# A change to a kernel

A Trainium2 kernel in raw Bass. Each change is traced through the code before it is run; then its result is given, and at the end why.

## The inputs

From the reference program:

~~~python
kernel_name = 'mk_audio_tower_d1_tok_audfeat512_r4_8caf32'
~~~

The reference program's inputs, by name, type and shape:

~~~text
x: float32 [16, 375, 64]
L0_tok_kernel: float32 [9, 64, 128]
L0_tok_bias: float32 [128]
L0_attn_Wq: float32 [128, 128]
L0_attn_bq: float32 [128]
L0_attn_Wk: float32 [128, 128]
L0_attn_bk: float32 [128]
L0_attn_Wo: float32 [128, 128]
L0_attn_bo: float32 [128]
L0_attn_gamma: float32 [128]
L0_attn_beta: float32 [128]
L0_ffn_Wq: float32 [512, 128]
L0_ffn_bq: float32 [512]
L0_ffn_ln_g: float32 [64]
L0_ffn_ln_b: float32 [64]
L0_ffn_keys0: float32 [64, 32]
L0_ffn_keys1: float32 [64, 32]
L0_ffn_expert_down: float32 [4096, 128]
L0_ffn_expert_up: float32 [4096, 128]
~~~

## The kernel

This version passes the check below. Parts that the changes do not touch are left out, as marked.

~~~python
import numpy as np
import concourse.bass as bass
from concourse import mybir
from concourse.alu_op_type import AluOpType as ALU
from contextlib import ExitStack
B, L, C = 16, 375, 64
TAPS, D = 9, 128
T = L - TAPS + 1
NT = 124
OFF = [0, 122, T - NT]
FIRST = [0, 2, OFF[1] + NT - OFF[2]]
KEYS = [OFF[1], OFF[2] - OFF[1], NT]
RADII = [24 // 2, 168 // 2, 180 // 2]
XT = L // 3
H, QD, HALF, PK, TOP = 8, 64, 32, 64, 16
CELLS = [(a, c) for a in range(TOP) for c in range(TOP) if (a + 1) * (c + 1) <= TOP]
NC = len(CELLS)
PAIRS = H // 2
# ... lines 19 to 26 left out
SCORE_SCALE = 1.0 / float(np.sqrt(np.float32(D)))
# ... lines 28 to 52 left out
def build(nc, x, tok_kernel, tok_bias, wq, bq, wk, bk, wo, bo, gamma, beta, fwq, fbq, lng, lnb,
# ... lines 54 to 58 left out
    with ctx:
        def sb(name, shape, dt=f32):
            return ctx.enter_context(nc.sbuf_tensor(name, shape, dt))
        def sem(name):
            return ctx.enter_context(nc.semaphore(name))
        def col(v):
            return v.rearrange("(p a) -> p a", a=1)
# ... lines 66 to 70 left out
        id16 = sb("id16", [128, 128], f16)
# ... lines 72 to 80 stand in the diff
        power = sb("power", [128, 2, 16])
# ... lines 82 to 85 left out
        vecs = sb("vecs", [128, 4 * D + 2 * QD])
        tokb, bob, gam, bet = (vecs[0:NT, i * D:(i + 1) * D] for i in range(4))
# ... lines 88 to 96 stand in the diff
        wgk = sb("wgk", [D, PAIRS, 4 * PK])
        bias_row = sb("bias_row", [1, H * QD])
        bias96 = sb("bias96", [96, 3 * H * QD], bf16)
        bias9T = sb("bias9T", [128, PAIRS, H + 1])
# ... lines 101 to 149 left out
        hn = sb("hn", [NT, 3, D])
# ... lines 151 to 160 stand in the diff
        scores = [sb(f"scores{p}", [NT, H, 2, PK]) for p in range(2)]
# ... lines 162 to 191 left out
        bias9, bias9k = bias_parts3[0][:, 0:H * QD], bias_parts3[0][:, H * QD:3 * H * QD]
        banks3 = ctx.enter_context(nc.psum_tensor("banks3", [128, 3 * 512], f32))
        bankA, bankB, bankC = (banks3[:, i * 512:(i + 1) * 512] for i in range(3))
# ... lines 195 to 200 stand in the diff
        ffn = bankM[0:NT, 512:512 + D]
        turn_in, conv_in, attn_in, ffn_in = (sem(f"{n}_in") for n in ("turn", "conv", "attn", "ffn"))
        zeroed = sem("zeroed")
# ... lines 204 to 210 stand in the diff
        x_turned = sem("x_turned")
# ... lines 212 to 250 left out
        q_done = sem("q_done")
# ... lines 252 to 262 stand in the diff
        vals_scaled = sem("vals_scaled")
# ... lines 264 to 288 left out
        def linker(eng, s, per, call):
            count = [0]
            def link(ins, wait=True):
                count[0] += 1
                assert count[0] <= per
                ins.then_inc(s, 1)
                if wait:
                    eng.wait_ge(s, per * call + count[0])
            return link
        def wait(eng, s, value):
            if not isinstance(value, int) or value > 0:
                eng.wait_ge(s, value)
# ... lines 301 to 308 left out
            def tile(self, t):
                return 3 * self.b + t
            def slot(self, t):
                return (self.par + t) % 2
        def do(step, c, *rest):
            if c.exists:
                step(c, *rest)
        def at(c, b):
            return isinstance(c.j, int) and c.b == b
        def at_most(value, top):
            return min(value, top) if isinstance(value, int) else value
        def high(v):
            return v.bitcast(bf16)[..., 1::2]
# ... lines 322 to 338 left out
        attn_loads += [(wq_sb[:, :], wq), (wk_sb[:, :], wk), (bq_sb[:, :], col(bq)), (bk_sb[:, :], col(bk)), (wo_sb[:, :], wo)]
        ffn_loads = [(fwq_in[:, :, :], fwq.rearrange("(k p) d -> p k d", p=128)), (fbq_row, row(fbq)),
# ... lines 341 to 346 stand in the diff
        @block.sync
        def _(sp):
            def load_x(c):
                b = c.b
                wait(sp, x_turned, b - 1)
                x_b, slot = batch(x, b), x_in[c.par]
                sp.dma_start(slot[:, :, 0, :], x_b[0:L, :].rearrange("(t p) c -> p t c", t=3)).then_inc(x_loaded[c.par], 16)
                sp.dma_start(slot[:, 0:2, 1, :], x_b[1:1 + 2 * XT, :].rearrange("(t p) c -> p t c", t=2)).then_inc(x_loaded[c.par], 16)
                sp.dma_start(slot[0:XT - 1, 2, 1, :], x_b[1 + 2 * XT:L, :]).then_inc(x_loaded[c.par], 16)
            def store(c, t):
# ... lines 357 to 359 left out
                sp.dma_start(batch(out, b)[OFF[t] + f:OFF[t] + NT, :], o_sb[f:NT, t, :]).then_inc(stored[t], 16)
            def start():
                sp.dma_start(id32[:, :], ident).then_inc(turn_in, 16)
                sp.wait_ge(setup_pool, 1)
                load_x(Batch(0, 0))
                for dst, src in attn_loads:
                    sp.dma_start(dst, src).then_inc(attn_in, 16)
                for dst, src in ffn_loads:
                    sp.dma_start(dst, src).then_inc(ffn_in, 16)
# ... lines 369 to 377 stand in the diff
                for r in range(3):
                    for i in range(3):
                        at = 32 * r + (H + 1) * i
                        sp.dma_start(bias_in[at:at + H + 1, :], bias_parts3[r]).then_inc(bias_sent, 16)
# ... lines 382 to 396 left out
        def _(pool):
# ... lines 398 to 417 left out
            def other_masks():
                pool.wait_ge(masks_ready, 1)
                for t in range(3):
                    for w in range(3):
                        lo, hi = band(t, w)
                        last = g.affine_select(out=masks[t, w][:, :], in_=masks[t, w][:, :], compare_op=ALU.is_ge, fill=NEG,
# ... lines 424 to 430 stand in the diff
                g.memset(std3[:, H:H + 1], 1.0)
                for j in range(SHIFTS):
                    last = g.memset(digit_bias[:, j:j + 1], -(EL - 1) / 2.0 / EL - VALUES * j)
                last.then_inc(setup_pool, 1)
                pool.wait_ge(setup_dve, 2)
                link = linker(pool, setup_key, 2, 0)
                link(g.tensor_scalar(key_n[:, :], key_n[:, :], 1.0e-24, None, ALU.max))
                link(g.tensor_tensor(key_n[:, :], key_n[:, :], power[0:PK, 0, 0:2], ALU.pow))
            def p1_windows(c):
                b = c.b
                link = linker(pool, sq_win_ready, 3, b)
# ... lines 442 to 446 left out
            def p1_norm(c):
                b = c.b
                link = linker(pool, wnorm_ready, 2, b)
# ... lines 450 to 471 left out
            def p1_sbias(c, t):
# ... lines 473 to 476 left out
            def p1_xb(c):
# ... lines 478 to 481 left out
            def p1_h(c):
                b = c.b
                link = linker(pool, h_ready, 3, b)
# ... lines 485 to 488 left out
                link(g.tensor_tensor(h[c.par][:, :, :], h[c.par][:, :, :], h0[:, :, :], ALU.add), wait=False)
            def q_std(c, t):
                n = c.tile(t)
# ... lines 492 to 503 stand in the diff
                wait(pool, vals_scaled, 2 * (n - 1))
                g.tensor_tensor(qscale[c.slot(t)][:, :, :].rearrange("p h s -> p (h s)"), nmx[:, :, :].rearrange("p h s -> p (h s)"),
# ... lines 506 to 537 left out
            def select(c, t):
# ... lines 539 to 542 left out
                g.tensor_tensor(wcell[:, 2, :, :], taken[:, :, :], ce[:, :, :], ALU.mult).then_inc(weights, 1)
                pool.wait_ge(exp_ready, n + 1)
                g.tensor_tensor(wsel[:, :, :], taken[:, :, :], cx[:, :, :], ALU.mult).then_inc(weights, 1)
            def normalise(c, t):
# ... lines 547 to 549 left out
                g.tensor_tensor(wn[:, :, :], wsel[:, :, :], wrec[:, :].unsqueeze(2).to_broadcast([NT, H, NC]), ALU.mult).then_inc(weights, 1)
                pool.wait_ge(whigh_ready, n + 1)
# ... lines 552 to 569 stand in the diff
                do(p1_norm, c + 2)
                do(rank_sums, c, 1, 1)
                do(rank_sums, c, 1, 2)
# ... lines 573 to 590 stand in the diff
        @block.scalar
        def _(act):
# ... lines 593 to 604 left out
            def copy_keys():
                act.wait_ge(setup_pe, 3)
                a.activation(wg_rows[:, :, :].rearrange("p k d -> p (k d)"), bankS[:, 0:PAIRS * D], ACT.Copy).then_inc(setup_act, 1)
                act.wait_ge(setup_pe, 4)
                a.activation(key_bd[:, :], bankQ[:, 0:4 * PK], ACT.Copy).then_inc(setup_act, 1)
                act.wait_ge(setup_pe, 5)
                a.activation(bias9T[:, :, :].rearrange("p k n -> p (k n)"), bankM[:, 0:PAIRS * (H + 1)], ACT.Copy).then_inc(setup_act, 1)
            def copy_products():
                act.wait_ge(setup_pe, 6)
# ... lines 614 to 619 stand in the diff
                act.wait_ge(bias_sent, 160)
                a.activation(bias96[:, :], high(bias_in), ACT.Copy).then_inc(setup_act, 1)
            def p1_xT(c):
# ... lines 623 to 626 left out
                a.activation(xT[:, :], bankA[:, 0:L], ACT.Copy).then_inc(xT_ready, 1)
# ... lines 628 to 694 left out
            def p1_axT(c, t):
# ... lines 696 to 705 left out
            def q_gelu(c, low):
# ... lines 707 to 711 left out
                for q in range(TG):
                    last = a.activation(into[:, :, q], of[:, :, q], ACT.Gelu, scale=own_sb[:, q:q + 1])
                last.then_inc(gelu_done, 1)
# ... lines 715 to 735 stand in the diff
                wait(act, ranked, 16 * (n - 1))
                a.activation(scores[c.slot(t)][:, :, :, :].rearrange("p h s e -> p (h s e)"), bankS[0:NT, :], ACT.Copy)\
                 .then_inc(scores_ready, 1)
            def index_floats(c, t):
# ... lines 740 to 742 left out
                a.activation(idxf[c.slot(t)][:, :, :, :], idx[c.slot(t)][:, :, :, :], ACT.Copy, scale=1.0 / WSCALE).then_inc(idxf_ready, 1)
            def cell_exp(c, t):
# ... lines 745 to 748 left out
            def best_exps(c, t):
# ... lines 750 to 752 left out
            def mark(c, t):
# ... lines 754 to 757 left out
            def weight_high(c, t):
# ... lines 759 to 761 left out
            def cells_T(c, t):
# ... lines 763 to 769 left out
            def merged_weights(c, t):
# ... lines 771 to 775 left out
                for j in range(SHIFTS):
                    last = a.activation(eh[:, j, :, :], merged[:, :, 2 * NT:3 * NT], ACT.Identity, bias=digit_bias[:, j:j + 1], scale=1.0 / EL)
                last.then_inc(high_ready, 1)
# ... lines 779 to 856 stand in the diff
# ... lines 857 to 859 left out
            def turn_weights():
# ... lines 861 to 863 left out
                last.then_inc(setup_pe, 1)
                e.transpose(bankM[:, 0:128], down_in[:, :], id32[:, :]).then_inc(setup_pe, 1)
            def key_products():
# ... lines 867 to 878 left out
                last.then_inc(setup_pe, 1)
                pe.wait_ge(setup_act, 5)
                for k in range(PAIRS):
                    last = e.matmul(bankS[:, k * 4 * PK:(k + 1) * 4 * PK], wg_rows[:, k, :], key_bd[:, :], start=True, stop=True)
                last.then_inc(setup_pe, 1)
# ... lines 884 to 889 stand in the diff
                pe.wait_ge(x_loaded[c.par], 48 * (c.j + 1))
# ... lines 891 to 894 left out
            def p1_conv(c):
# ... lines 896 to 904 left out
            def p1_sum_sq(c):
# ... lines 906 to 962 left out
            def p1_wo(c, t):
# ... lines 964 to 972 left out
# ... lines 973 to 979 stand in the diff
            def q_product(c, t):
# ... lines 981 to 1026 stand in the diff
                    part = bankS[0:NT, k * 512:(k + 1) * 512]
                    e.matmul(part, hnT[c.par][:, t, :], wgk[:, 2 * k:2 * k + 2, :].rearrange("p k n -> p (k n)"), start=True, stop=False)
                    last = e.matmul(part, std96T[:, :], bias96[:, (1 + k) * H * QD:(2 + k) * H * QD], start=False, stop=True)
                last.then_inc(scored, 1)
            def turn_cells(c, t):
# ... lines 1032 to 1035 left out
                for i in range(3 * PAIRS):
                    k, part = i // 3, i % 3
# ... lines 1038 to 1040 left out
            def merge_cells(c, t):
# ... lines 1042 to 1062 left out
            def experts_out(c, t):
                m = c.tile(t)
                pe.wait_ge(prod_ready, m + 1)
                for l in range(EL):
# ... lines 1067 to 1132 stand in the diff
            v = nc.vector
# ... lines 1134 to 1146 left out
            def key_norms():
                dve.wait_ge(ffn_in, FFN_LOADED)
                setup_link(v.tensor_tensor(key_sq[:, :, :], key_in[:, :, :], key_in[:, :, :], ALU.mult))
                setup_link(v.tensor_reduce(out=key_n[:, :], in_=key_sq[:, :, :], axis=X, op=ALU.add))
            def centred_weights():
                dve.wait_ge(setup_act, 2)
                for wt, mean in ((fwqT[:, :], fmean[:, :]), (fbq_row, bmean[:, :])):
                    w3 = wt.rearrange("p (h q) -> p h q", h=H)
                    setup_link(v.tensor_reduce(out=mean, in_=w3, axis=X, op=ALU.add))
                    setup_link(v.tensor_scalar(mean, mean, 1.0 / QD, None, ALU.mult))
                    setup_link(v.tensor_tensor(w3, w3, mean.unsqueeze(2).to_broadcast([w3.shape[0], H, QD]), ALU.subtract))
                dve.wait_ge(setup_act, 3)
                for q in range(TG):
                    last = v.tensor_copy(down_x[:, :, :, q], downT[:, :].rearrange("p (h l) -> p l h", l=EL))
                setup_link(last)
                gain, bias = (vecs[:, 4 * D + i * QD:4 * D + (i + 1) * QD] for i in range(2))
                setup_link(v.tensor_tensor(wgT[:, :].rearrange("p (h q) -> p h q", h=H), fwqT[:, :].rearrange("p (h q) -> p h q", h=H),
                                           gain.unsqueeze(1).to_broadcast([D, H, QD]), ALU.mult))
                setup_link(v.tensor_tensor(bias9[0:H, :].rearrange("p (h q) -> p h q", h=H), id32[0:H, 0:H].unsqueeze(2).to_broadcast([H, H, QD]),
                                           bias[0:H, :].unsqueeze(1).to_broadcast([H, H, QD]), ALU.mult))
                setup_link(v.tensor_tensor(bias_row[:, :].rearrange("p (h q) -> p h q", h=H), fbq_row.rearrange("p (h q) -> p h q", h=H),
# ... lines 1168 to 1181 stand in the diff
                        last = v.tensor_scalar(key_z[:, k, HALF * k:HALF * (k + 1)], key_in[:, s, :], key_n[:, s:s + 1], None, ALU.mult)
# ... lines 1183 to 1189 stand in the diff
            def p1_wsq(c):
# ... lines 1191 to 1194 left out
            def p1_tscale(c):
                b = c.b
                link = linker(dve, tscale_ready, 2, b)
# ... lines 1198 to 1201 left out
            def p1_stats(c, i):
# ... lines 1203 to 1227 left out
            def p1_smax(c, t):
# ... lines 1229 to 1234 left out
                for w in range(3):
                    lo, hi = band(t, w)
                    last = v.tensor_tensor_reduce(out=masked[w][:, 0:hi - lo], in0=bankA[0:NT, lo - lo2:hi - lo2], in1=masks[t, w][:, :],
                                                  scale=1.0, scalar=-3.0e38, op0=ALU.add, op1=ALU.max, accum_out=smax[:, w:w + 1])
                last.then_inc(smax_ready, 1)
            def p1_rden(c, t):
# ... lines 1241 to 1244 left out
            def p1_res(c):
# ... lines 1246 to 1249 left out
                v.tensor_tensor(res[:, :, :].rearrange("p t d -> p (t d)"), bankC[0:NT, D:4 * D],
# ... lines 1251 to 1260 stand in the diff
                base = 16 * n + 8 * half + 2 * step
                if half == 0 and step == 0:
                    dve.wait_ge(scores_ready, n + 1)
                    wait(dve, cells_ready, 3 * (n - 1))
                    wait(dve, idxf_ready, n - 1)
                for q in range(2):
                    heads = [(4 * half + 2 * q + i, s) for i in range(2) for s in range(2)]
                    if step > 0:
                        dve.wait_ge(ranked, base - 1 + q)
                    settled(dve, passed_dve)
                    best8 = slice(0, 8) if step < 2 else slice(8, 16)
                    for hd, s in heads:
                        if step % 2 == 0:
                            last = v.max(out=v_[:, hd, s, best8], in_=src[:, hd, s, :])
                        else:
                            last = v.max_index(out=i_[:, hd, s, best8], in_max=v_[:, hd, s, best8], in_values=src[:, hd, s, :])
                    if step == 1:
                        for hd, s in heads:
                            last = v.match_replace(out=src[:, hd, s, :], in_to_replace=v_[:, hd, s, best8], in_values=src[:, hd, s, :], imm_value=NEG)
                    last.then_inc(ranked, 1)
# ... lines 1281 to 1338 left out
            def sum_exps(c, t):
                n = c.tile(t)
                dve.wait_ge(best_exp_ready, n + 1)
                v.tensor_reduce(out=wsum[:, :], in_=best_exp[:, :, :], axis=X, op=ALU.add).then_inc(chosen, 1)
            def invert_sums(c, t):
                n = c.tile(t)
                wait(dve, weights, 4 * n)
# ... lines 1346 to 1363 stand in the diff
                do(rank, c + -1, 1, 1, 2)
# ... lines 1365 to 1449 stand in the diff
_INS = ["x", "L0_tok_kernel", "L0_tok_bias", "L0_attn_Wq", "L0_attn_bq", "L0_attn_Wk", "L0_attn_bk", "L0_attn_Wo", "L0_attn_bo",
        "L0_attn_gamma", "L0_attn_beta", "L0_ffn_Wq", "L0_ffn_bq", "L0_ffn_ln_g", "L0_ffn_ln_b", "L0_ffn_keys0", "L0_ffn_keys1",
        "L0_ffn_expert_down", "L0_ffn_expert_up"]
def kernel(**inputs):
# ... lines 1454 to 1456 left out
    arrays, args = {}, []
# ... lines 1458 to 1464 stand in the diff
    out = nc.dram_tensor("out_0", (B, T, D), mybir.dt.float32, kind="ExternalOutput").ap()
# ... lines 1466 to 1468 left out
~~~

## The check

Each version is built for the chip and then run in the instruction-level simulator with its race detector on. The run must end, and the outputs must be finite and agree with the reference within bounds. A version can fail by a data race, a semaphore race, a deadlock, NaN or inf, wrong values, a read of memory that it has not written, or a refusal by the build. The simulator fills memory that was never written with NaN and refuses most reads of bytes that still belong to an earlier tile.

## Change 1, to the kernel above

~~~diff
--- before.py
+++ after.py
@@ -72,9 +72,11 @@
         idb = sb("idb", [128, 128], bf16)
         merge_sb = sb("merge_sb", [2 * NC, 2 * SLOTS], f16)
         own_sb = sb("own_sb", [128, TG])
-        blocks_sb = sb("blocks_sb", [128, 6])
+        blocks_sb = sb("blocks_sb", [128, 7])
+        gain_col, bias_col = sb("gain_col", [128, 1]), sb("bias_col", [128, 1])
+        q_sum_w = sb("q_sum_w", [128, 10])
+        q_lin = sb("q_lin", [D, 20])
         ones = sb("ones", [128, 128])
-        ones3 = sb("ones3", [3, NT], bf16)
         third = sb("third", [128, 1])
         eps3, tiny3, minus_scale = sb("eps3", [NT, 3]), sb("tiny3", [NT, 3]), sb("minus_scale", [NT, 3])
         digit_bias = sb("digit_bias", [128, SHIFTS])
@@ -88,9 +90,6 @@
         fbq_row = fbq_in[:, :]
         fwq_in = sb("fwq_in", [128, 4, D])
         fwqT = sb("fwqT", [D, H * QD])
-        fbq3 = sb("fbq3", [3, H * QD], bf16)
-        fbq_part = sb("fbq_part", [1, 2, H * QD], bf16)
-        fbq_rest = sb("fbq_rest", [1, 2, H * QD])
         eps8, guard8 = sb("eps8", [NT, H]), sb("guard8", [NT, H])
         wgT = sb("wgT", [D, H * QD])
         wg_rows = sb("wg_rows", [128, PAIRS, D])
@@ -151,10 +150,13 @@
         hnT = [sb(f"hnT{p}", [D, 3, NT]) for p in range(2)]
         act_g = [sb(f"act_g{p}", [128, 3, NG, EL, TG]) for p in range(2)]
         sqT = sb("sqT", [128, PAIRS * NT])
+        half_sums = sb("half_sums", [NT, PAIRS, 8])
+        nlin = sb("nlin", [NT, H, 2])
         qvar = sb("qvar", [NT, H])
         std3 = sb("std3", [NT, 32])
         std96T = sb("std96T", [96, NT], bf16)
         qguard = sb("qguard", [NT, H])
+        nss = sb("nss", [NT, H, 2])
         nmx = sb("nmx", [NT, H, 2])
         qscale = [sb(f"qscale{p}", [NT, H, 2]) for p in range(2)]
         val_s = sb("val_s", [NT, H, 2, TOP])
@@ -195,6 +197,7 @@
         bankQ = ctx.enter_context(nc.psum_tensor("bankQ", [128, 512], f32))
         bankS = ctx.enter_context(nc.psum_tensor("bankS", [128, 1024], f32))
         bankM = ctx.enter_context(nc.psum_tensor("bankM", [128, 1024], f32))
+        q_sums_ps = bankQ[0:NT, 0:10 * PAIRS].rearrange("p (k c) -> p k c", c=10)
         wcT_ps = bankS[0:2 * NC, :].bitcast(f16).rearrange("p (k n) -> p k n", k=2)
         merged = bankM[:, :].rearrange("p (k n) -> p k n", k=2)
         coef = bankM[:, 0:NG * EL * TG].rearrange("p (g l t) -> p g l t", g=NG, l=EL)
@@ -204,7 +207,6 @@
         masks_ready = sem("masks_ready")
         setup_pool, setup_dve, setup_act, setup_pe = (sem(f"setup_{e}") for e in ("pool", "dve", "act", "pe"))
         passed_dve, passed_pool = sem("passed_dve"), sem("passed_pool")
-        setup_fbq, fbq_spread = sem("setup_fbq"), sem("fbq_spread")
         setup_key = sem("setup_key")
         setup_parts, bias_sent = sem("setup_parts"), sem("bias_sent")
         x_loaded = [sem(f"x_loaded{p}") for p in range(2)]
@@ -252,11 +254,11 @@
         squared = sem("squared")
         qsum_done = sem("qsum_done")
         qvar_ready = sem("qvar_ready")
-        squared2 = sem("squared2")
+        lin_done = sem("lin_done")
+        sums_ready = sem("sums_ready")
         std_ready = sem("std_ready")
         std_turned = sem("std_turned")
         stdT_ready = sem("stdT_ready")
-        q2_done = sem("q2_done")
         nss_ready = sem("nss_ready")
         nmx_ready = sem("nmx_ready")
         qscale_ready = sem("qscale_ready")
@@ -341,6 +343,8 @@
                      (vecs[:, 4 * D:4 * D + QD], every(lng)), (vecs[:, 4 * D + QD:4 * D + 2 * QD], every(lnb)),
                      (key_in[:, 0, :], keys0), (key_in[:, 1, :], keys1), (down_in[:, :], down[0:128, :]),
                      (own_sb[:, :], own), (blocks_sb[:, :], blocks), (merge_sb[:, :], merge)]
+        for i in range(2):
+            ffn_loads += [(gain_col[i * QD:(i + 1) * QD, :], col(lng)), (bias_col[i * QD:(i + 1) * QD, :], col(lnb))]
         for t in range(TG):
             ffn_loads.append((up_x[t:128:TG, :, :], up[0:128, :].rearrange("(h l) o -> h l o", l=EL)))
         ATTN_LOADED, FFN_LOADED = 16 * len(attn_loads), 16 * len(ffn_loads)
@@ -369,9 +373,6 @@
             def spread():
                 sp.wait_ge(setup_dve, 12)
                 sp.dma_start(bias9[H:H + 1, :], bias_row[:, :]).then_inc(bias_sent, 16)
-                sp.wait_ge(setup_fbq, 5)
-                for k in range(2):
-                    sp.dma_start(fbq3[1 + k:2 + k, :], fbq_part[0:1, k, :]).then_inc(fbq_spread, 16)
             def send_parts():
                 sp.wait_ge(setup_parts, 2)
                 sp.wait_ge(zeroed, 2)
@@ -424,7 +425,6 @@
                                                base=OFF[t] - lo + RADII[w], pattern=[[-1, hi - lo]], channel_multiplier=1)
                 last.then_inc(masks_ready, 1)
             def setup_ffn():
-                g.memset(ones3[:, :], 1.0)
                 g.memset(eps8[:, :], 1.0e-5)
                 g.memset(guard8[:, :], 1.0e-24)
                 g.memset(std3[:, H + 1:32], 0.0)
@@ -492,12 +492,24 @@
                 link = linker(pool, std_ready, 4, n)
                 pool.wait_ge(qvar_ready, n + 1)
                 wait(pool, std_turned, n)
+                wait(pool, nss_ready, 2 * n)
                 wait(pool, nmx_ready, n)
                 link(g.tensor_tensor(std3[:, 0:H], qvar[:, :], power[0:NT, 1, 0:H], ALU.pow))
                 for i in range(2):
                     part, rest = std3[:, i * (H + 1):(i + 1) * (H + 1)], std3[:, (i + 1) * (H + 1):(i + 2) * (H + 1)]
                     link(g.tensor_tensor(rest, part, high(part), ALU.subtract), wait=i == 0)
                 link(g.tensor_tensor(qguard[:, :], qvar[:, :], guard8[:, :], ALU.mult), wait=False)
+            def q_nss(c, t):
+                n = c.tile(t)
+                link = linker(pool, nss_ready, 2, n)
+                pool.wait_ge(sums_ready, n + 1)
+                pool.wait_ge(std_ready, 4 * n + 1)
+                wait(pool, nmx_ready, n)
+                by_pair = lambda v: v.rearrange("p (k h) s -> p k h s", h=2)
+                lin, squares = (half_sums[:, :, i:i + 4].rearrange("p k (h s) -> p k h s", s=2) for i in (4, 0))
+                std = std3[:, 0:H].rearrange("p (k h) -> p k h", h=2).unsqueeze(3).to_broadcast([NT, PAIRS, 2, 2])
+                link(g.tensor_tensor(by_pair(nlin[:, :, :]), lin, std, ALU.mult))
+                link(g.tensor_tensor(by_pair(nss[:, :, :]), by_pair(nlin[:, :, :]), squares, ALU.add), wait=False)
             def q_scale(c, t):
                 n = c.tile(t)
                 pool.wait_ge(nmx_ready, n + 1)
@@ -552,18 +564,16 @@
                 pool.wait_ge(weights, 4 * n + 3)
                 g.tensor_tensor(wcell[:, 1, :, :], wn[:, :, :], wcell[:, 0, :, :], ALU.subtract).then_inc(weights, 1)
             def body(c):
-                do(q_std, c, 1)
-                do(p1_xb, c + 1)
-                do(p1_sbias, c + 1, 2)
                 do(rank_sums, c, 0, 0)
                 do(rank_sums, c, 0, 1)
+                do(p1_windows, c + 2)
                 do(rank_sums, c, 0, 2)
                 do(q_scale, c, 1)
                 do(select, c, 0)
-                do(p1_windows, c + 2)
                 do(normalise, c, 0)
                 do(p1_rstd, c + 1, 1)
                 do(q_std, c, 2)
+                do(q_nss, c, 2)
                 do(p1_h, c + 1)
                 do(rank_sums, c, 1, 0)
                 do(p1_rstd, c + 1, 2)
@@ -573,18 +583,23 @@
                 do(p1_h0, c + 2)
                 do(q_std, c + 1, 0)
                 do(p1_rstd, c + 2, 0)
+                do(select, c, 1)
                 do(q_scale, c, 2)
-                do(select, c, 1)
+                if at(c, -2):
+                    other_masks()
+                    setup_ffn()
                 do(normalise, c, 1)
                 do(rank_sums, c, 2, 0)
                 do(rank_sums, c, 2, 1)
+                do(q_nss, c + 1, 0)
+                do(p1_sbias, c + 2, 0)
                 do(q_scale, c + 1, 0)
-                if at(c, -2):
-                    other_masks()
-                    setup_ffn()
+                do(p1_xb, c + 2)
                 do(rank_sums, c, 2, 2)
-                do(p1_sbias, c + 2, 0)
                 do(p1_sbias, c + 2, 1)
+                do(q_std, c + 1, 1)
+                do(q_nss, c + 1, 1)
+                do(p1_sbias, c + 2, 2)
                 do(select, c, 2)
                 do(normalise, c, 2)
             run(pool, start, body, lambda: None)
@@ -614,6 +629,9 @@
                 a.activation(wgk[:, :, :].rearrange("p k n -> p (k n)"), bankS[:, :], ACT.Copy).then_inc(setup_act, 1)
                 act.wait_ge(setup_pe, 7)
                 a.activation(bias9k, bankM[0:H + 1, 0:4 * PAIRS * PK], ACT.Copy).then_inc(setup_act, 1)
+                act.wait_ge(setup_pe, 8)
+                a.activation(q_lin[:, :], bankQ[:, 0:20], ACT.Copy).then_inc(setup_act, 1)
+                a.activation(bias9[:, 0:4 * PAIRS], bankQ[0:H + 1, 20:20 + 4 * PAIRS], ACT.Copy, scale=blocks_sb[0:H + 1, 6:7]).then_inc(setup_act, 1)
                 act.wait_ge(ffn_in, FFN_LOADED)
                 act.wait_ge(setup_pool, 3)
             def copy_parts():
@@ -715,21 +733,25 @@
             def q_squares(c, t):
                 n = c.tile(t)
                 act.wait_ge(q_done, n + 1)
-                a.activation(sqT[:, :], bankQ[:, 0:PAIRS * NT], ACT.Square, scale=QD ** -0.5).then_inc(squared, 1)
+                for k in range(PAIRS):
+                    last = a.activation(sqT[:, k * NT:(k + 1) * NT], bankQ[:, k * NT:(k + 1) * NT], ACT.Square, bias=q_lin[:, 16 + k:17 + k])
+                last.then_inc(squared, 1)
             def q_var(c, t):
                 n = c.tile(t)
                 act.wait_ge(qsum_done, n + 1)
                 wait(act, std_ready, 4 * n)
-                a.activation(qvar[:, :], bankQ[0:NT, 0:H], ACT.Identity, bias=eps8[:, 0:1]).then_inc(qvar_ready, 1)
+                a.activation(qvar[:, :].rearrange("p (k h) -> p k h", h=2), q_sums_ps[:, :, 0:2], ACT.Identity, bias=eps8[:, 0:1]).then_inc(qvar_ready, 1)
             def q_stdT(c, t):
                 n = c.tile(t)
                 act.wait_ge(std_turned, n + 1)
                 wait(act, scored, n)
-                a.activation(std96T[:, :], bankQ[0:96, 0:NT], ACT.Copy).then_inc(stdT_ready, 1)
-            def q_norms(c, t):
-                n = c.tile(t)
-                act.wait_ge(q2_done, n + 1)
-                a.activation(sqT[:, :], bankQ[:, 0:PAIRS * NT], ACT.Square).then_inc(squared2, 1)
+                wait(act, lin_done, n)
+                a.activation(std96T[:, :], bankQ[0:96, NT:2 * NT], ACT.Copy).then_inc(stdT_ready, 1)
+            def q_halves(c, t):
+                n = c.tile(t)
+                act.wait_ge(lin_done, n + 1)
+                wait(act, nss_ready, 2 * n)
+                a.activation(half_sums[:, :, :], q_sums_ps[:, :, 2:10], ACT.Copy).then_inc(sums_ready, 1)
             def q_scores(c, t):
                 n = c.tile(t)
                 act.wait_ge(scored, n + 1)
@@ -779,78 +801,78 @@
                 a.activation(expert[:, :, :], merged[:, :, 2 * NT:3 * NT], ACT.Copy).then_inc(high_ready, 1)
                 a.activation(wm[:, :, :, :].rearrange("p k s n -> p k (s n)"), merged[:, :, 0:2 * NT], ACT.Copy).then_inc(wm_ready, 1)
             def body(c):
-                do(q_squares, c, 1)
+                do(best_exps, c + -1, 2)
+                do(p1_probs, c + 1, 0)
+                do(p1_diag, c + 1, 0)
                 if not at(c, 0):
                     do(q_scores, c, 0)
+                do(cell_exp, c + -1, 2)
+                do(q_squares, c, 1)
+                do(q_var, c, 1)
                 do(mark, c + -1, 2)
-                do(p1_diag, c + 1, 0)
-                do(q_var, c, 1)
-                do(weight_high, c + -1, 2)
                 do(p1_probs, c + 1, 1)
                 do(p1_attnT, c + 1, 0)
+                do(p1_diag, c + 1, 1)
+                do(q_stdT, c, 1)
+                do(p1_xT, c + 2)
+                do(p1_axT, c + 1, 0)
+                do(weight_high, c + -1, 2)
+                do(p1_probs, c + 1, 2)
+                do(p1_attnT, c + 1, 1)
+                do(q_halves, c, 1)
                 do(cells_T, c + -1, 2)
-                do(p1_diag, c + 1, 1)
-                do(p1_axT, c + 1, 0)
-                do(q_stdT, c, 1)
-                do(p1_probs, c + 1, 2)
-                do(q_norms, c, 1)
-                do(p1_attnT, c + 1, 1)
+                do(p1_diag, c + 1, 2)
                 do(index_floats, c, 0)
+                do(p1_axT, c + 1, 1)
                 do(merged_weights, c + -1, 2)
+                do(best_exps, c, 0)
                 do(q_scores, c, 1)
-                do(p1_diag, c + 1, 2)
-                do(best_exps, c, 0)
+                do(mark, c, 0)
                 do(cell_exp, c, 0)
-                do(p1_axT, c + 1, 1)
-                do(mark, c, 0)
                 do(p1_attnT, c + 1, 2)
-                do(p1_xT, c + 2)
-                do(q_squares, c, 2)
                 do(p1_axT, c + 1, 2)
+                do(weight_high, c, 0)
                 if at(c, -1):
                     copy_keys()
-                do(weight_high, c, 0)
+                do(q_squares, c, 2)
                 do(q_var, c, 2)
                 do(p1_ln, c + 1, 1)
+                do(cells_T, c, 0)
                 if at(c, -1):
                     copy_products()
-                do(cells_T, c, 0)
                 do(p1_convT, c + 2)
                 do(q_stdT, c, 2)
                 do(merged_weights, c, 0)
-                do(q_norms, c, 2)
+                do(q_halves, c, 2)
                 do(p1_ln, c + 1, 2)
                 do(q_scores, c, 2)
+                do(index_floats, c, 1)
                 do(p1_hnT, c + 1)
-                do(index_floats, c, 1)
                 do(p1_tanh, c + 2)
                 do(q_squares, c + 1, 0)
                 do(q_var, c + 1, 0)
-                do(mark, c, 1)
                 if at(c, -1):
                     copy_parts()
                 if at(c, -2):
                     copy_weights()
-                do(q_stdT, c + 1, 0)
                 do(cell_exp, c, 1)
                 do(best_exps, c, 1)
+                do(mark, c, 1)
+                do(q_stdT, c + 1, 0)
                 do(p1_ln, c + 2, 0)
-                do(q_norms, c + 1, 0)
-                do(p1_xlT, c + 2)
+                do(q_halves, c + 1, 0)
                 do(weight_high, c, 1)
-                do(q_gelu, c + 1, 0)
-                do(p1_qk, c + 2)
-                do(q_gelu, c + 1, 1)
-                do(cells_T, c, 1)
                 if at(c, -1):
                     q_scores(c + 1, 0)
+                do(q_gelu, c + 1, 0)
+                do(p1_xlT, c + 2)
+                do(cells_T, c, 1)
+                do(q_gelu, c + 1, 1)
+                do(index_floats, c, 2)
+                do(p1_qk, c + 2)
                 do(q_gelu, c + 1, 2)
-                do(index_floats, c, 2)
                 do(merged_weights, c, 1)
                 do(q_gelu, c + 1, 3)
-                do(cell_exp, c, 2)
-                do(p1_probs, c + 2, 0)
-                do(best_exps, c, 2)
             run(act, start, body, lambda: None)
         @block.tensor
         def _(pe):
@@ -884,6 +906,11 @@
                 pe.wait_ge(setup_act, 6)
                 for k in range(PAIRS):
                     last = e.matmul(bankM[0:H + 1, k * 4 * PK:(k + 1) * 4 * PK], bias9T[:, k, :], key_bd[:, :], start=True, stop=True)
+                last.then_inc(setup_pe, 1)
+                for k in range(PAIRS):
+                    e.matmul(bankQ[:, 4 * k:4 * k + 4], wg_rows[:, k, :], q_sum_w[:, 6:10], start=True, stop=True)
+                    e.matmul(bankQ[:, 16 + k:17 + k], fbq_row[:, k * 128:(k + 1) * 128], ones[0:1, 0:1], start=True, stop=True)
+                    last = e.matmul(bankQ[0:H + 1, 20 + 4 * k:24 + 4 * k], bias9T[:, k, :], q_sum_w[:, 6:10], start=True, stop=True)
                 last.then_inc(setup_pe, 1)
             def p1_turn_x(c):
                 b = c.b
@@ -973,7 +1000,7 @@
             def q_inner(c, low):
                 b = c.b
                 if low == 0:
-                    pe.wait_ge(nmx_ready, 3 * b + 1)
+                    pe.wait_ge(sums_ready, 3 * b + 1)
                 wait(pe, gelu_done, EL * b + low)
                 e.matmul(bankQ[:, 0:3 * NT], down_x[:, low, :, :].rearrange("p h t -> p (h t)"),
                          hnT[c.par][:, :, :].rearrange("p t n -> p (t n)"), start=True, stop=True).then_inc(inner_done, 1)
@@ -981,46 +1008,38 @@
                 b, n = c.b, c.tile(t)
                 pe.wait_ge(hnT_ready, b + 1)
                 if at(c, 0):
-                    pe.wait_ge(setup_act, 8)
-                    pe.wait_ge(setup_pool, 3)
-                    pe.wait_ge(fbq_spread, 32)
-                wait(pe, nmx_ready, n)
+                    pe.wait_ge(setup_act, 10)
+                wait(pe, sums_ready, n)
                 if t == 1:
                     pe.wait_ge(gelu_done, EL * (b + 1))
                 for k in range(PAIRS):
-                    e.matmul(bankQ[:, k * NT:(k + 1) * NT], fwqT[:, k * 128:(k + 1) * 128], hnT[c.par][:, t, :], start=True, stop=False)
-                    last = e.matmul(bankQ[:, k * NT:(k + 1) * NT], fbq3[:, k * 128:(k + 1) * 128], ones3[:, :], start=False, stop=True)
+                    last = e.matmul(bankQ[:, k * NT:(k + 1) * NT], fwqT[:, k * 128:(k + 1) * 128], hnT[c.par][:, t, :], start=True, stop=True)
                 last.then_inc(q_done, 1)
             def q_sums(c, t):
                 n = c.tile(t)
                 pe.wait_ge(squared, n + 1)
                 for k in range(PAIRS):
-                    last = e.matmul(bankQ[0:NT, 2 * k:2 * k + 2], sqT[:, k * NT:(k + 1) * NT], blocks_sb[:, 0:2], start=True, stop=True)
+                    last = e.matmul(bankQ[0:NT, 10 * k:10 * k + 6], sqT[:, k * NT:(k + 1) * NT], q_sum_w[:, 0:6], start=True, stop=True)
                 last.then_inc(qsum_done, 1)
             def q_turn_std(c, t):
                 n = c.tile(t)
                 pe.wait_ge(std_ready, 4 * n + 3)
                 for r in range(3):
-                    last = e.matmul(bankQ[32 * r:32 * (r + 1), 0:NT], high(std3[:, :]), idb[0:NT, 0:NT], start=True, stop=True)
+                    last = e.matmul(bankQ[32 * r:32 * (r + 1), NT:2 * NT], high(std3[:, :]), idb[0:NT, 0:NT], start=True, stop=True)
                 last.then_inc(std_turned, 1)
-            def q_second(c, t):
+            def q_linear(c, t):
                 n = c.tile(t)
                 pe.wait_ge(stdT_ready, n + 1)
                 if at(c, 0) and t == 0:
-                    pe.wait_ge(setup_act, 9)
-                for k in range(PAIRS):
-                    e.matmul(bankQ[:, k * NT:(k + 1) * NT], wgT[:, k * 128:(k + 1) * 128], hnT[c.par][:, t, :], start=True, stop=False)
-                    last = e.matmul(bankQ[:, k * NT:(k + 1) * NT], bias96[:, k * 128:(k + 1) * 128], std96T[:, :], start=False, stop=True)
-                last.then_inc(q2_done, 1)
-            def q_half_sums(c, t):
-                n = c.tile(t)
-                pe.wait_ge(squared2, n + 1)
-                for k in range(PAIRS):
-                    last = e.matmul(bankQ[0:NT, 4 * k:4 * k + 4], sqT[:, k * NT:(k + 1) * NT], blocks_sb[:, 2:6], start=True, stop=True)
-                last.then_inc(nss_ready, 1)
+                    pe.wait_ge(setup_act, 11)
+                by_pair = lambda v: v.rearrange("p (k c) -> p k c", c=4)
+                e.matmul(q_sums_ps[:, :, 6:10], hnT[c.par][:, t, :], by_pair(q_lin[:, 0:16]), start=True, stop=False)
+                e.matmul(q_sums_ps[:, :, 6:10], std96T[:, :], by_pair(bias96[:, 0:16]), start=False, stop=True).then_inc(lin_done, 1)
             def q_score(c, t):
                 n = c.tile(t)
                 pe.wait_ge(stdT_ready, n + 1)
+                if at(c, 0) and t == 0:
+                    pe.wait_ge(setup_act, 11)
                 wait(pe, scores_ready, n)
                 wait(pe, wcT_ready, n - 1)
                 for k in range(2):
@@ -1067,66 +1086,63 @@
                     last = e.matmul(ffn, prod[:, l, :], up_x[:, l, :], start=l == 0, stop=l == EL - 1)
                 last.then_inc(ffn_done, 1)
             def body(c):
-                do(p1_scores, c, 2)
+                do(q_linear, c + -1, 1)
+                do(p1_wo, c, 0)
                 do(turn_cells, c + -2, 2)
                 do(experts_out, c + -2, 1)
-                do(q_turn_std, c + -1, 1)
-                do(p1_ax, c, 0)
-                do(p1_turn_attn, c, 1)
-                do(q_second, c + -1, 1)
+                do(p1_ax, c, 1)
                 do(merge_cells, c + -2, 2)
                 do(q_score, c + -1, 1)
-                do(q_half_sums, c + -1, 1)
-                do(p1_wo, c, 0)
-                do(p1_ax, c, 1)
                 do(p1_turn_attn, c, 2)
-                do(p1_turn_x, c + 1)
-                do(q_product, c + -1, 2)
                 do(p1_wo, c, 1)
                 do(p1_ax, c, 2)
+                do(p1_wo, c, 2)
                 do(scatter, c + -2, 2)
-                do(p1_wo, c, 2)
+                do(q_product, c + -1, 2)
                 do(q_sums, c + -1, 2)
                 do(experts_out, c + -2, 2)
+                do(turn_cells, c + -1, 0)
                 if at(c, 0):
                     key_products()
+                do(p1_conv, c + 1)
+                do(p1_sum_sq, c + 1)
                 if at(c, -1):
                     turn_weights()
-                do(turn_cells, c + -1, 0)
-                do(p1_conv, c + 1)
+                do(q_turn_std, c + -1, 2)
                 do(merge_cells, c + -1, 0)
-                do(q_turn_std, c + -1, 2)
-                do(p1_sum_sq, c + 1)
-                do(q_second, c + -1, 2)
+                do(q_linear, c + -1, 2)
                 do(q_score, c + -1, 2)
-                do(q_half_sums, c + -1, 2)
+                do(p1_turn_conv, c + 1)
                 do(p1_turn_hn, c)
-                do(p1_turn_conv, c + 1)
                 do(q_product, c, 0)
                 do(q_sums, c, 0)
                 do(scatter, c + -1, 0)
                 do(q_turn_std, c, 0)
-                do(q_second, c, 0)
+                do(q_linear, c, 0)
                 do(experts_out, c + -1, 0)
-                do(q_half_sums, c, 0)
-                do(p1_turn_xl, c + 1)
-                do(q_inner, c, 0)
-                do(p1_project, c + 1)
-                do(q_inner, c, 1)
                 if at(c, 0):
                     q_score(c, 0)
+                do(q_inner, c, 0)
+                do(p1_turn_xl, c + 1)
+                do(turn_cells, c + -1, 1)
+                do(q_inner, c, 1)
+                do(p1_project, c + 1)
+                do(q_inner, c, 2)
+                do(merge_cells, c + -1, 1)
                 do(p1_scores, c + 1, 0)
-                do(turn_cells, c + -1, 1)
-                do(q_inner, c, 2)
-                do(p1_scores, c + 1, 1)
-                do(merge_cells, c + -1, 1)
                 do(q_inner, c, 3)
                 if not at(c, 0):
                     do(q_score, c, 0)
+                do(p1_scores, c + 1, 1)
                 do(q_product, c, 1)
                 do(q_sums, c, 1)
+                do(p1_turn_attn, c + 1, 0)
+                do(p1_scores, c + 1, 2)
                 do(scatter, c + -1, 1)
-                do(p1_turn_attn, c + 1, 0)
+                do(p1_ax, c + 1, 0)
+                do(p1_turn_x, c + 2)
+                do(q_turn_std, c, 1)
+                do(p1_turn_attn, c + 1, 1)
             run(pe, start, body, lambda: None)
         @block.vector
         def _(dve):
@@ -1168,14 +1184,11 @@
                                            gain[0:1, :].unsqueeze(1).to_broadcast([1, H, QD]), ALU.mult))
                 dve.wait_ge(masks_ready, 2)
             def bias_parts():
-                part = linker(dve, setup_fbq, 5, 0)
-                part(v.tensor_copy(fbq3[0:1, :], fbq_row))
-                part(v.tensor_tensor(fbq_rest[:, 0, :], fbq_row, fbq3[0:1, :], ALU.subtract))
-                part(v.tensor_copy(fbq_part[:, 0, :], fbq_rest[:, 0, :]))
-                part(v.tensor_tensor(fbq_rest[:, 1, :], fbq_rest[:, 0, :], fbq_part[:, 0, :], ALU.subtract))
-                part(v.tensor_copy(fbq_part[:, 1, :], fbq_rest[:, 1, :]))
                 dve.wait_ge(setup_key, 2)
                 dve.wait_ge(zeroed, 2)
+                v.tensor_copy(q_sum_w[:, 0:2], blocks_sb[:, 0:2])
+                v.tensor_scalar(q_sum_w[:, 2:6], blocks_sb[:, 2:6], gain_col[:, 0:1], gain_col[:, 0:1], ALU.mult, ALU.mult)
+                v.tensor_scalar(q_sum_w[:, 6:10], blocks_sb[:, 2:6], bias_col[:, 0:1], 2.0, ALU.mult, ALU.mult)
                 for hd in range(2):
                     for s in range(2):
                         k = 2 * hd + s
@@ -1183,7 +1196,7 @@
                 setup_link(last)
             def split_bias():
                 part = linker(dve, setup_parts, 2, 0)
-                dve.wait_ge(setup_act, 8)
+                dve.wait_ge(setup_act, 10)
                 dve.wait_ge(bias_sent, 16)
                 for r in range(2):
                     part(v.tensor_tensor(bias_parts3[r + 1], bias_parts3[r], high(bias_parts3[r]), ALU.subtract))
@@ -1251,10 +1264,10 @@
                                 xb[:, :, :].rearrange("p t d -> p (t d)"), ALU.add).then_inc(res_ready, 1)
             def q_guard(c, t):
                 n = c.tile(t)
-                dve.wait_ge(nss_ready, n + 1)
+                dve.wait_ge(nss_ready, 2 * (n + 1))
                 dve.wait_ge(std_ready, 4 * (n + 1))
                 wait(dve, qscale_ready, n)
-                v.tensor_tensor(nmx[:, :, :], bankQ[0:NT, 0:2 * H].rearrange("p (h s) -> p h s", s=2), qguard[:, :].unsqueeze(2).to_broadcast([NT, H, 2]), ALU.max).then_inc(nmx_ready, 1)
+                v.tensor_tensor(nmx[:, :, :], nss[:, :, :], qguard[:, :].unsqueeze(2).to_broadcast([NT, H, 2]), ALU.max).then_inc(nmx_ready, 1)
             def rank(c, t, half, step):
                 n = c.tile(t)
                 src, v_, i_ = scores[c.slot(t)], val[c.slot(t)], idx[c.slot(t)]
@@ -1346,18 +1359,15 @@
                 dve.wait_ge(chosen, 10 * n + 9)
                 v.reciprocal(wrec[:, :], wsum[:, :]).then_inc(chosen, 1)
             def body(c):
-                if at(c, -1):
-                    key_norms()
-                do(invert_sums, c + -1, 0)
-                do(rank, c + -1, 1, 0, 0)
-                do(rank, c + -1, 1, 0, 1)
+                do(p1_res, c)
+                do(product, c + -2, 2)
+                do(p1_stats, c, 1)
                 do(rank, c + -1, 1, 0, 2)
-                do(product, c + -2, 2)
-                do(p1_res, c)
-                do(p1_stats, c, 1)
                 do(p1_moments, c, 1)
                 do(rank, c + -1, 1, 0, 3)
                 do(rank, c + -1, 1, 1, 0)
+                if at(c, -1):
+                    key_norms()
                 do(p1_shift, c, 1)
                 do(finish, c + -2, 2)
                 do(rank, c + -1, 1, 1, 1)
@@ -1365,85 +1375,88 @@
                 do(rank, c + -1, 1, 1, 3)
                 do(p1_stats, c, 2)
                 do(p1_moments, c, 2)
+                do(one_low, c + -1, 0)
                 if at(c, 0):
                     split_bias()
                 do(one_high, c + -1, 0, 0)
-                do(one_low, c + -1, 0)
                 do(p1_shift, c, 2)
                 do(p1_wsq, c + 1)
                 do(one_high, c + -1, 0, 1)
+                do(q_guard, c + -1, 2)
                 do(low_weights, c + -1, 0)
-                do(q_guard, c + -1, 2)
+                do(p1_tscale, c + 1)
                 do(rank, c + -1, 2, 0, 0)
-                do(p1_tscale, c + 1)
                 do(choose, c + -1, 1, 0)
                 do(choose, c + -1, 1, 1)
                 do(choose, c + -1, 1, 2)
                 do(choose, c + -1, 1, 3)
                 do(p1_stats, c + 1, 0)
+                do(sum_exps, c + -1, 1)
                 do(p1_moments, c + 1, 0)
                 do(rank, c + -1, 2, 0, 1)
                 do(p1_shift, c + 1, 0)
-                if at(c, -1):
-                    centred_weights()
                 do(product, c + -1, 0)
-                do(sum_exps, c + -1, 1)
+                do(invert_sums, c + -1, 1)
                 do(rank, c + -1, 2, 0, 2)
                 do(rank, c + -1, 2, 0, 3)
-                do(finish, c + -1, 0)
-                do(invert_sums, c + -1, 1)
-                do(q_guard, c, 0)
                 do(rank, c + -1, 2, 1, 0)
                 do(rank, c + -1, 2, 1, 1)
                 do(rank, c + -1, 2, 1, 2)
+                do(q_guard, c, 0)
+                do(finish, c + -1, 0)
                 do(rank, c + -1, 2, 1, 3)
-                do(p1_smax, c + 1, 0)
+                if at(c, 0):
+                    for step in range(4):
+                        rank(c, 0, 0, step)
+                if at(c, -1):
+                    centred_weights()
                 do(choose, c + -1, 2, 0)
                 do(choose, c + -1, 2, 1)
                 do(choose, c + -1, 2, 2)
                 do(choose, c + -1, 2, 3)
                 do(one_high, c + -1, 1, 0)
+                do(p1_smax, c + 1, 0)
                 do(one_low, c + -1, 1)
                 do(one_high, c + -1, 1, 1)
+                do(p1_rden, c + 1, 0)
                 do(low_weights, c + -1, 1)
-                if at(c, 0):
-                    for step in range(4):
-                        rank(c, 0, 0, step)
+                do(p1_smax, c + 1, 1)
                 do(sum_exps, c + -1, 2)
-                do(p1_rden, c + 1, 0)
-                do(p1_smax, c + 1, 1)
-                do(invert_sums, c + -1, 2)
                 if not at(c, 0):
                     do(rank, c, 0, 0, 0)
                     do(rank, c, 0, 0, 1)
-                if not at(c, 0):
-                    do(rank, c, 0, 0, 2)
-                do(product, c + -1, 1)
                 do(p1_rden, c + 1, 1)
+                do(invert_sums, c + -1, 2)
                 do(p1_smax, c + 1, 2)
-                if not at(c, 0):
-                    do(rank, c, 0, 0, 3)
                 if at(c, 0):
                     for step in range(4):
                         rank(c, 0, 1, step)
                 if not at(c, 0):
+                    do(rank, c, 0, 0, 2)
+                if not at(c, 0):
+                    do(rank, c, 0, 0, 3)
+                if not at(c, 0):
                     do(rank, c, 0, 1, 0)
                     do(rank, c, 0, 1, 1)
                     do(rank, c, 0, 1, 2)
-                do(finish, c + -1, 1)
-                do(p1_rden, c + 1, 2)
+                do(product, c + -1, 1)
                 if not at(c, 0):
                     do(rank, c, 0, 1, 3)
+                do(p1_rden, c + 1, 2)
                 do(choose, c, 0, 0)
+                do(finish, c + -1, 1)
                 do(choose, c, 0, 1)
                 do(choose, c, 0, 2)
+                do(choose, c, 0, 3)
                 do(one_high, c + -1, 2, 0)
                 do(one_low, c + -1, 2)
                 do(q_guard, c, 1)
                 do(one_high, c + -1, 2, 1)
-                do(choose, c, 0, 3)
+                do(low_weights, c + -1, 2)
                 do(sum_exps, c, 0)
-                do(low_weights, c + -1, 2)
+                do(rank, c, 1, 0, 0)
+                do(rank, c, 1, 0, 1)
+                do(invert_sums, c, 0)
                 if at(c, -1):
                     bias_parts()
             run(dve, start, body, lambda: None)
@@ -1458,7 +1471,9 @@
     given = [(name, np.ascontiguousarray(inputs[name])) for name in _INS]
     given += [("merge", merge_matrix()), ("identity", np.eye(128, dtype=np.float32)),
               ("own", np.tile(np.eye(TG, dtype=np.float32), (EH, 1))),
-              ("blocks", np.concatenate([np.kron(np.eye(k, dtype=np.float32), np.ones((128 // k, 1), np.float32)) for k in (2, 4)], 1))]
+              ("blocks", np.concatenate([np.kron(np.eye(2, dtype=np.float32), np.full((QD, 1), 1.0 / QD, np.float32)),
+                                         np.kron(np.eye(4, dtype=np.float32), np.ones((HALF, 1), np.float32)),
+                                         np.where(np.arange(128) < H, 0.5, 1.0).astype(np.float32)[:, None]], 1))]
     for name, a in given:
         arrays[f"in_{name}"] = a
         args.append(nc.dram_tensor(f"in_{name}", a.shape, mybir.dt.from_np(a.dtype), kind="ExternalInput").ap())
~~~

### Trace

1. The diff, in its order:
   - SBUF: `blocks_sb` grows to 7 columns. `gain_col`, `bias_col`, `q_sum_w` [128,10], `q_lin` [128,20], `half_sums`, `nlin` and `nss` are added. `ones3`, `fbq3`, `fbq_part` and `fbq_rest` go.
   - PSUM: `q_sums_ps` views bankQ[0:124, 0:40] as 4 x 10.
   - Semaphores: `lin_done` and `sums_ready` replace `squared2` and `q2_done`; `setup_fbq` and `fbq_spread` go.
   - Loads: four 64-row column loads join `ffn_loads`. SP `spread` loses its fbq3 part.
   - Pool: `q_nss` is new, `q_std` gains a wait, and the body is reordered.
   - ACT: two setup copies, bias inside `q_squares`, a strided `q_var`, `q_stdT` on columns 124:248, `q_halves` for `q_norms`, and a new body order.
   - PE: setup matmuls (setup_pe 8), one matmul per pair in `q_product`, six columns in `q_sums`, `q_linear`, and a new body order with `p1_turn_x` at c+2.
   - DVE: `q_sum_w` in `bias_parts`, `q_guard` from SBUF, and a new body order.
   - Host: `blocks` carries 1/QD and a 0.5/1 column.

2. Is the new norm formula right? The old one was the sum over a half of (g q + b std)^2. The new one is sum g²q² + std(2 sum g b q + std sum b²). `q_sum_w[:, 2:6]` holds g² times the block, and columns 6:10 hold 2b times the block. Rows 0..7 of `bias9` carry b, so their product is 2 sum b², and the 0.5 scale makes it sum b². Row 8 carries g times fbq and scale 1, giving 2 sum g b fbq, which pairs with the 1.0 in std3 column 8. `q_nss` multiplies by std and adds the squares. The algebra agrees.

3. Is the variance still a mean? `ACT.Square` loses its QD ** -0.5 scale, and blocks columns 0:2 now hold 1/64. The bias fbq comes from `q_lin[:, 16 + k]`, one column of a K=1 matmul of `fbq_row` against `ones[0:1, 0:1]`. It is the centred fbq. That agrees too.

4. Setup counts. `copy_keys` gives setup_act 4, 5, 6; wgk is 7, bias9k 8, q_lin 9, bias9[:, 0:16] 10, bias96 11. The waits of 10 in `q_product` and `split_bias` and of 11 in `q_linear` and `q_score` match. On PE, bias9k is setup_pe 7 and the new group is 8. The new bankQ writes follow `setup_act, 6`, after the key_bd read at 5. `q_product(0)` overwrites bankQ only after 10. `q_sum_w` is written by DVE before the key_z group whose `setup_link(last)` ends the block. VectorE is strict FIFO, and key_bd is built from key_z. `gain_col` is covered by FFN_LOADED in `key_norms`.

5. bankQ across one tile. `q_sums` writes 10k..10k+5. `q_turn_std` writes 124:248 with start=True. `q_linear` writes 6:10 of each pair, start=True then start=False. Do the starts lose columns 2:6? The Trainium skill's PSUM page says such a start clears bits and not data, so the squares stay. The second linear matmul meets set bits and adds. `q_halves` reads after `lin_done`, and the next `q_product` waits `sums_ready, n`. No two engines meet in the bank here.

6. Does `p1_turn_x(n+1)` destroy live bankA scores? It now follows `p1_scores(n,2)`. `p1_smax` moves scores from bankA to SBUF `masked`. The waits that hold turn_x behind it are in left-out lines. ACT's early `p1_xT(n+1)` is compatible with a wait on smax. The SP body that loads x is also left out, so that side stays open.

7. The new Pool waits against the new orders. `q_nss(c,t)` has `pool.wait_ge(sums_ready, n + 1)`, and `sums_ready` is incremented only by ACT's `q_halves`. For batch n, the end of Pool body c = n-2 reads: `p1_sbias(n,0)`, `q_scale(n-1,0)`, `p1_xb(n)`, `rank_sums`, `p1_sbias(n,1)`, `q_std(n-1,1)`, `q_nss(n-1,1)`, `p1_sbias(n,2)`, `select(n-2,2)`, `normalise(n-2,2)`.
   ACT body c = n-1 reads: `p1_probs(n,0)`, ..., `q_squares(n-1,1)`, `q_var(n-1,1)`, ..., `p1_probs(n,1)`, ..., `q_stdT(n-1,1)`, `p1_xT(n+1)`, `p1_axT(n,0)`, `weight_high`, `p1_probs(n,2)`, `p1_attnT(n,1)`, `q_halves(n-1,1)`.
   So Pool will not issue `p1_sbias(n,2)` until ACT has passed `p1_probs(n,2)`.

8. Does `p1_probs(n,2)` need `p1_sbias(n,2)`? Both bodies are in left-out lines. The printed names are `smax[:, w:w+1]` per window with `smax_ready`, `minus_scale` of [NT, 3], and masked scores in SBUF without the maximum subtracted. The scaled negative maximum per tile is what an exp takes as its bias, so sbias stands between smax and probs. The old orders fit this: Pool ran `q_std(c,1)` then `p1_sbias(c+1,2)`, and ACT ran `p1_probs(c+1,2)` before `q_norms(c,1)`, with no Pool wait on a later ACT result between them.

9. Trip by hand. For n = 0, `q_nss(-1,1)` does not exist, so Pool goes straight to `p1_sbias(0,2)`. For n = 1, at Pool c = -1: `q_nss(0,1)` is tile 1 and waits `sums_ready >= 2`. `q_halves(0,0)` has given 1. The second comes from `q_halves(0,1)`, behind `p1_probs(1,2)` in ACT body 0. That waits for the bias from `p1_sbias(1,2)`, the Pool instruction after `q_nss(0,1)`. Both sides stand still. Each later batch has the same order.

10. Could another tile's increment satisfy the wait? `sums_ready` rises once per tile, in tile order, only on ACT. It cannot reach 2 otherwise. The other q_nss placements look different: `q_nss(c+1,0)` precedes `p1_sbias(c+2,0)`, and in ACT `q_halves(c+1,0)` precedes the next body's `p1_probs(c+2,0)`. That pair is consistent. `q_nss(c,2)` follows all three sbias calls of batch c+1 and is consistent as well. Only the tile 1 pair is crossed.

11. Weighing. The arithmetic, setup counts and bankQ use hold. The crossed order of Pool `q_nss(n-1,1)` / `p1_sbias(n,2)` against ACT `p1_probs(n,2)` / `q_halves(n-1,1)` forms a cycle on every schedule, from batch 1, provided probs takes sbias, which the names strongly indicate. The forecast is a hang.

Verdict before the run: it deadlocks (chance of passing: 14 in 100).

### Result

The version deadlocked.

~~~text
DeadlockException: Deadlock detected!
simulate(): machine quiescent with 5 timeline(s) still parked — deadlock:
  Core 0: ACT waits for PL, PL waits for ACT.
  The program has branches, so an instruction said to be still to come may never run.
  Core 0: ACT is stuck at I-2756 (EventSemaphore, just before kernel.py:696): sbias_ready (Sem146) is 5 and must be >= 6. PL I-452 (TensorTensor, kernel.py:476) would add 1, but comes 4 instructions after I-446, where PL is stuck; 18 more instructions would add to it.
  Core 0: PL is stuck at I-446 (EventSemaphore, just before kernel.py:511): sums_ready (Sem168) is 1 and must be >= 2. ACT I-2765 (Activation, kernel.py:754) would add 1, but comes 7 instructions after I-2756, where ACT is stuck; 22 more instructions would add to it.
  Core 0: DVE is stuck at I-10408 (EventSemaphore, just before kernel.py:1257): probs_ready (Sem147) is 5 and must be >= 6. ACT I-2759 (Activation, kernel.py:696) would add 1, but comes 3 instructions after I-2756, where ACT is stuck; 18 more instructions would add to it.
  Core 0: SP is stuck at I-113 (DMACopy, kernel.py:364): out_ready (Sem198) is 0 and must be >= 1. DVE I-10810 (TensorScalarPtr, kernel.py:1332) would add 1, but comes 326 instructions after I-10408, where DVE is stuck; 23 more instructions would add to it.
  Core 0: PE is stuck at I-5053 (EventSemaphore, just before kernel.py:987): attnT_ready (Sem151) is 4 and must be >= 5. ACT I-2762 (Activation, kernel.py:712) would add 1, but comes 5 instructions after I-2756, where ACT is stuck; 19 more instructions would add to it.
~~~

## Trying a fix

Steps 7 to 9 found it: Pool, in `q_nss(0,1)`, wants `sums_ready` 2; ACT, before `q_halves(0,1)`, wants `sbias_ready` 6. Passing `p1_sbias` alone likely leaves a twin: `weight_high(c-1,2)` also precedes `q_halves(c,1)`, so `q_nss` must follow `normalise` too, while `q_std` stays early.

~~~diff
--- before.py
+++ after.py
@@ -599,8 +599,8 @@
                 do(p1_sbias, c + 2, 1)
                 do(q_std, c + 1, 1)
-                do(q_nss, c + 1, 1)
                 do(p1_sbias, c + 2, 2)
                 do(select, c, 2)
                 do(normalise, c, 2)
+                do(q_nss, c + 1, 1)
             run(pool, start, body, lambda: None)
         @block.scalar
~~~

Pool now supplies the bias and finishes the weights of tile 2 before it waits for `q_halves`, so neither ACT wait ahead of `q_halves` depends on that Pool wait. `q_guard(c,1)` and `q_scale(c,1)` still come later, and no semaphore count changes. `q_std` before `select` rests on left-out waits of `cell_exp` and `best_exps`. A race or another crossed order in the new bodies, hidden by the early stop, is the main risk. Chance of passing: 69 in 100.

The patched version passed the check.

The run confirms in the simulator (the patched version was not run on a chip) that the moved `q_nss` removes the deadlock. It does not prove the twin: that `weight_high` waits for `normalise` is a guess at left-out lines, and no run tested the shorter move alone. The patch cures the fault. It gives up issuing `q_nss(c+1,1)` before `select(c,2)` and `normalise(c,2)`; the start of the next Pool body would likely do too.

## Why change 1 failed

The deciding rule is that an in-order queue parked on a wait issues nothing behind it, so two queues stop for good when each holds, behind its own wait, the increment that the other needs. It comes from the code's order and waits. Before the change Pool had no `q_nss`, and so no wait on the ACT copy that follows `p1_probs`. A chip would hang too: the code's semaphore waits cannot be satisfied, and the Trainium skill's page Debugging Trainium Hangs lists an unsatisfiable set of waits as a cause.

The trace in hindsight. Steps 7 to 9 decided it, and the message bears out their cycle, tile and counts. Step 8 inferred from names, over left-out lines, that probs waits for sbias; the message's wait on `sbias_ready` confirms it.

Step 10 compared the `q_nss` calls with the sbias calls alone. Whether `weight_high` crossed the same wait was not asked there, and the runs leave it open.

The doubt of step 6, on `p1_turn_x` and left-out waits, is settled for the simulator by the patched version, which leaves that order alone and passes.

To carry over. When a body gains a wait on another engine's result, or is reordered around one, check that no instruction issued after that wait feeds, directly or through a third engine, something the other engine must pass before it gives the result.
